# A change to a kernel

A Trainium2 kernel in raw Bass. Each change is traced through the code before it is run; then its result is given, and at the end why.

## The kernel

This version passes the check below. Parts that the changes do not touch are left out, as marked.

~~~python
import concourse.bass as bass
from concourse import mybir
from contextlib import ExitStack
F32 = mybir.dt.float32
F32R = mybir.dt.float32r
BF16 = mybir.dt.bfloat16
I32 = mybir.dt.int32
U32 = mybir.dt.uint32
U16 = mybir.dt.uint16
ACT = mybir.ActivationFunctionType
ALU = mybir.AluOpType
P = 128
# ... lines 13 to 15 left out
        self.N, self.D = x.shape
        self.E = src.shape[0]
        self.KD = self.D // P
        self.H = self.D // 2
        self.R = self.D + 8
# ... lines 21 to 23 left out
        self.EP = -(-self.E // (4 * P)) * 2
        self.ET = 2 * self.EP
# ... lines 26 to 29 left out
def repeat(row):
    return row.rearrange("(k n) -> k n", k=1).to_broadcast([P, row.shape[0]])
def edge_tables(nc, s, io, keep, mk, pieces):
    ctx = ExitStack()
    with ctx:
        def sb(name, shape, dt=F32):
            return ctx.enter_context(nc.sbuf_tensor("tb_" + name, shape, dt))
        def sem(name):
            return mk.enter_context(nc.semaphore("tb_" + name))
        ET, A = s.ET, s.A
# ... lines 40 to 57 left out
        rows_in = sem("rows_in")
# ... lines 59 to 61 left out
        w_lo = sem("w_lo")
# ... lines 63 to 69 left out
        with nc.Block() as block:
# ... lines 71 to 110 left out
            def _(dve):
# ... lines 112 to 129 left out
                def split_lo(n):
                    _w, hi, lo = pieces[n]
                    dve.wait_ge(w_hi, n + 1)
                    nc.vector.tensor_tensor(lo, stage[:, n % 2, :], hi.bitcast(F32), ALU.subtract).then_inc(w_lo, 1)
# ... lines 134 to 146 left out
                weights = keep.weights[:, :].rearrange("p (a v) -> p a v", v=4)
# ... lines 148 to 156 left out
            def _(act):
                for n, (_w, hi, _lo) in enumerate(pieces):
                    act.wait_ge(w_in[n % 2], 16 * (n // 2 + 1))
                    nc.scalar.copy(hi, stage[:, n % 2, :]).then_inc(w_hi, 1)
# ... lines 161 to 164 left out
                nc.scalar.activation(roots[:, :, :], counts[:, :, :], ACT.Sqrt).then_inc(std_ready, 1)
# ... lines 166 to 176 left out
def conv1(nc, s, io, keep, mk):
    ctx = ExitStack()
    with ctx:
        def sb(name, shape, dt=F32):
            return ctx.enter_context(nc.sbuf_tensor("c1_" + name, shape, dt))
        def sem(name):
            return mk.enter_context(nc.semaphore("c1_" + name))
        D, H, KD, NT, LAST, R = s.D, s.H, s.KD, s.NT, s.LAST, s.R
# ... lines 185 to 199 left out
        eps = sb("eps", [P, 1])
# ... lines 201 to 216 left out
        added = sem("added")
# ... lines 218 to 223 left out
        rows = lambda t: P if not isinstance(t, int) or t < NT - 1 else LAST
        block_rows = lambda ap, t: ap[bass.ds(t * P, rows(t)), :]
        MAIN = NT - 3
        with nc.Block() as block:
            @block.sync
            def _(sp):
                def loads(t, par):
                    sp.wait_ge(normed, t + 1)
                    sp.dma_start(xt[0:rows(t), par, :], block_rows(io.x, t)).then_inc(x_in[par], 16)
                    sp.wait_ge(y_ready, t + 1)
                    sp.dma_start(pt[0:rows(t), par, :], block_rows(io.pe, t)).then_inc(pe_in[par], 16)
                def clear(t):
                    sp.dma_start(block_rows(io.sums, t), zeros[0:rows(t), 0:D]).then_inc(cleared, 16)
# ... lines 237 to 248 left out
                for i in range(2):
                    spare = slice(s.N + i * P, s.N + (i + 1) * P)
                    sp.dma_start(io.g[spare, :], zeros[:, :]).then_inc(cleared, 16)
                    sp.dma_start(io.sums[spare, :], zeros[:, 0:D]).then_inc(cleared, 16)
# ... lines 253 to 256 left out
            def _(pool):
                for v, n in ((normed, 2), (y_ready, 2), (transposed, 2), (lo_ready, 2), (products, 4),
                             (u_ready, 2), (added, 2), (squared, 2), (sq_added, 1),
                             (u_out[0], 32), (u_out[1], 32), (ranked, 1)):
                    pool.sem_inc(v, n)
# ... lines 262 to 265 left out
                pool.memset(eps[:, :], EPS).then_inc(ready, 1)
                pool.wait_ge(ready, 1)
                def add_squares(t, n):
                    pool.wait_ge(sq_added, t + 1)
                    pool.wait_ge(squared, t + 3)
                    pool.sem_inc(pool_gate, 1)
                    pool.tensor_tensor(keep.acc2[0:n, :], keep.acc2[0:n, :], sq[0:n, :], ALU.add).then_inc(sq_added, 1)
# ... lines 273 to 277 left out
            def _(act):
                def norm(t, par):
                    act.wait_ge(ln_dve, 4 * t + 2)
                    nc.scalar.activation(small[:, par, 0:1], mv[:, par, 1:2], ACT.Sqrt, bias=eps[:, 0:1]).then_inc(std_ready, 1)
                    act.wait_ge(transposed, t + 1)
                    act.wait_ge(ln_dve, 4 * t + 4)
                    nc.scalar.activation(y[:, par, :], xt[:, par, :], ACT.Identity, scale=small[:, par, 1:2],
                                         bias=small[:, par, 2:3]).then_inc(normed, 1)
                def split_hi(t, par):
                    act.wait_ge(transposed, t + 3)
                    act.wait_ge(products, 2 * t + 2)
                    nc.scalar.copy(y_hi[:, par, :, :], ps_t[par][:, :, :]).then_inc(hi_ready, 1)
                def store_and_square(t, par):
                    act.wait_ge(u_ready, 2 * t + 4)
                    for to in (io.u, io.g):
                        act.dma_start(block_rows(to, t), ut[0:rows(t), par, :]).then_inc(u_out[par], 16)
# ... lines 294 to 313 left out
            def _(dve):
                def norm_constants(t, par, use):
                    dve.wait_ge(x_in[par], 16 * use)
                    nc.vector.bn_stats(stats[:, par, 0, :], xt[:, par, 0:H])
                    nc.vector.bn_stats(stats[:, par, 1, :], xt[:, par, H:D]).then_inc(ln_dve, 1)
                    dve.wait_ge(ln_dve, 4 * t + 1)
                    dve.sem_inc(dve_gate, 1)
                    nc.vector.bn_aggr(mv[:, par, :], stats[:, par, :, :]).then_inc(ln_dve, 1)
                    dve.wait_ge(std_ready, t + 1)
                    nc.vector.reciprocal(small[:, par, 1:2], small[:, par, 0:1]).then_inc(ln_dve, 1)
                    dve.wait_ge(ln_dve, 4 * t + 3)
                    nc.vector.tensor_scalar(small[:, par, 2:3], mv[:, par, 0:1], small[:, par, 1:2], -1.0,
                                            ALU.mult, ALU.mult).then_inc(ln_dve, 1)
                def add_positions(t, par, use):
                    dve.wait_ge(pe_in[par], 16 * use)
                    dve.wait_ge(normed, t + 3)
                    nc.vector.tensor_tensor(y[:, par, :], y[:, par, :], pt[:, par, :], ALU.add).then_inc(y_ready, 1)
                def split_lo(t, par):
                    dve.wait_ge(hi_ready, t + 1)
                    nc.vector.tensor_tensor(y_lo[:, par, :, :], ps_t[par][:, :, :], y_hi[:, par, :, :].bitcast(F32),
                                            ALU.subtract).then_inc(lo_ready, 1)
                def evacuate(t, par, use):
                    dve.wait_ge(u_out[par], 32 * use + 32)
                    dve.wait_ge(squared, t + 1)
                    dve.wait_ge(added, t + 1)
                    nc.vector.tensor_tensor(ut[:, par, D:D + 4], keep.weights[:, bass.ds(4 * t, 4)],
                                            keep.one[:, 0:1].to_broadcast([P, 4]), ALU.mult)
                    for h in range(2):
                        dve.wait_ge(products, 2 * t + h + 5)
                        nc.vector.tensor_scalar(ut[:, par, h * H:(h + 1) * H], ps_u[h][:, :], keep.dinv[:, bass.ds(t, 1)],
                                                None, ALU.mult).then_inc(u_ready, 1)
                    n = rows(t)
                    dve.wait_ge(u_ready, 2 * t + 4)
                    dve.wait_ge(added, t + 2)
                    nc.vector.scalar_tensor_tensor(out=keep.acc[0:n, :], in0=ut[0:n, par, 0:D], scalar=ut[0:n, par, D + 3:D + 4],
                                                   in1=keep.acc[0:n, :], op0=ALU.mult, op1=ALU.add).then_inc(added, 1)
# ... lines 350 to 374 left out
                dve.wait_ge(ranked, s.ET + 1)
# ... lines 376 to 395 left out
            def _(pe):
# ... lines 397 to 402 left out
                def multiply(t, par):
                    pe.wait_ge(lo_ready, t + 3)
                    for h in range(2):
                        pe.wait_ge(u_ready, 2 * t + h + 1)
                        at = slice(h * H, (h + 1) * H)
                        for k in range(KD):
                            hi, lo = y_hi[:, par, k, :], y_lo[:, par, k, :]
                            nc.tensor.matmul(ps_u[h][:, :], hi, keep.w_hi[:, k, at], start=k == 0, stop=False)
                            nc.tensor.matmul(ps_u[h][:, :], hi, keep.w_lo[:, k, at], start=False, stop=False)
                            r = nc.tensor.matmul(ps_u[h][:, :], lo, keep.w_hi[:, k, at], start=False, stop=k == KD - 1)
# ... lines 413 to 415 left out
                with pe.Fori(0, MAIN // 2) as it:
                    for par in range(2):
                        t = 2 * it + par
                        transposes(t + 1, 1 - par)
                        multiply(t, par)
                for t in range(MAIN, NT):
# ... lines 422 to 428 stand in the diff
        def sb(name, shape, dt=F32):
# ... lines 430 to 436 stand in the diff
        NB = 4
        z = sb("z", [P, NB, R])
        z_b = [z[:, b, 0:D] for b in range(NB)]
        if layer == 1:
            msg, sums = z_b, [sb(f"sums{b}", [P, R]) for b in range(NB)]
        else:
            msg = [sb(f"msg{b}", [P, D])[:, :] for b in range(NB)]
            sums = [sb(f"sums{b}", [P, D]) for b in range(2)] + [keep.acc, keep.acc2]
        same = sb("same", [P, 2, 2, 2 * P])
        g_idx = sb("g_idx", [P, NB], I32)
        a_idx = sb("a_idx", [P, NB], I32)
        eps = sb("eps", [P, 1])
# ... lines 449 to 456 stand in the diff
        w_lo = sem("w_lo")
        z_in = [sem(f"z_in{b}") for b in range(NB)]
        idx_step = sem("idx_step")
        pool_gate = sem("pool_gate")
        times_a = sem("times_a")
        scaled = sem("scaled")
        msg_ready = sem("msg_ready")
        same_ready = sem("same_ready")
        summed = sem("summed")
        sums_ready = sem("sums_ready")
# ... lines 467 to 473 stand in the diff
        offset = bass.IndirectOffsetOnAxis
# ... lines 475 to 482 stand in the diff
                        for j in range(2):
# ... lines 484 to 494 stand in the diff
                        pool.memset(sums[b][:, D:W], 0.0)
                pool.memset(eps[:, :], EPS).then_inc(ready, 1)
                pool.wait_ge(ready, 1)
                def gather_rows(k, b, pair, n):
                    if layer == 1:
                        pool.wait_ge(summed, pair + 1)
                    else:
                        pool.wait_ge(msg_ready, k + 1)
                    pool.sem_inc(pool_gate, 1)
                    pool.tensor_copy(g_idx[:, b:b + 1], keep.src_idx[:, bass.ds(k, 1)]).then_inc(idx_step, 1)
                    pool.wait_ge(idx_step, n + 1)
                    pool.sem_inc(pool_gate, 1)
                    pool.indirect_dma_start(z[:, b, :], None, source, offset(ap=g_idx[:, b:b + 1], axis=0),
                                            bounds_check=s.N - 1, oob_is_err=False).then_inc(z_in[b], 16)
                def add_to_target(q, par, use, n):
# ... lines 510 to 514 left out
                    if not isinstance(q, int) or q >= 1:
                        for i in range(2):
                            pool.wait_ge(sums_out[2 * (1 - par) + i], 16 * (use + par))
                    for i in range(2):
                        b = 2 * par + i
                        pool.wait_ge(sums_ready, 2 * q + i + 5)
                        pool.sem_inc(pool_gate, 1)
                        pool.indirect_dma_start(target, offset(ap=a_idx[:, b:b + 1], axis=0), sums[b][:, :], None,
                                                compute_op=ALU.add).then_inc(sums_out[b], 16)
# ... lines 524 to 530 left out
                with pool.Fori(0, EP // 2 - 2) as it:
# ... lines 532 to 535 left out
                gather_pair(EP - 1, 1, 3 * EP - 5)
                add_to_target(EP - 3, 1, EP // 2 - 2, 3 * EP - 3)
                add_to_target(EP - 2, 0, EP // 2 - 1, 3 * EP - 2)
                add_to_target(EP - 1, 1, EP // 2 - 1, 3 * EP - 1)
                for b in range(NB):
                    pool.wait_ge(sums_out[b], 16 * (EP // 2))
                if layer == 1:
                    pool.wait_ge(summed, EP + 2)
                    with pool.Fori(0, EP // 2) as it:
# ... lines 545 to 550 stand in the diff
                            pool.sem_inc(pool_gate, 1)
                            pool.indirect_dma_start(z[:, b, :], None, target,
                                                    offset(ap=g_idx[:, b:b + 1], axis=0)).then_inc(z_in[b], 16)
            @block.scalar
            def _(act):
# ... lines 556 to 562 stand in the diff
                def evacuate(q, par, use):
                    act.wait_ge(summed, q + 3)
                    for i in range(2):
                        b = 2 * par + i
                        if not isinstance(q, int) or q >= 2:
                            act.wait_ge(sums_out[b], 16 * use)
                        nc.scalar.copy(sums[b][:, 0:D], ps[par][i][:, :, :].rearrange("p a n -> p (a n)")).then_inc(sums_ready, 1)
                def pair(q, par):
                    if layer == 2:
# ... lines 572 to 583 left out
                pair(EP - 1, 1)
                evacuate(EP - 2, 0, EP // 2 - 1)
                evacuate(EP - 1, 1, EP // 2 - 1)
                if layer == 1:
                    act.wait_ge(w_lo, first_pair[-1] + 2)
                    with act.Fori(0, EP // 2) as it:
                        for b in range(NB):
                            k = NB * it + b
                            act.wait_ge(z_in[b], 16 * it + (8 * EP + 16))
                            act.wait_ge(added, k + 3)
                            nc.scalar.activation(sq[:, b % 2, :], z[:, b, 0:D], ACT.Square,
                                                 scale=z[:, b, D + 1:D + 2]).then_inc(squared, 1)
            @block.vector
# ... lines 597 to 609 stand in the diff
                    nc.vector.tensor_tensor(var, var, t, ALU.subtract).then_inc(bn_step, 1)
# ... lines 611 to 628 stand in the diff
                    dve.wait_ge(times_a, k + 1)
                    nc.vector.scalar_tensor_tensor(out=msg[b], in0=msg[b], scalar=z[:, b, D:D + 1],
                                                   in1=keep.bn_b[:, :], op0=ALU.mult, op1=ALU.add).then_inc(scaled, 1)
                def equality(q, par):
                    dve.wait_ge(summed, q + 1)
                    for i in range(2):
                        r = nc.vector.tensor_scalar(same[:, par, i, :], keep.dst_row[:, bass.ds(2 * P * q, 2 * P)],
                                                    keep.dst_col[:, bass.ds(2 * q + i, 1)], None, ALU.is_equal)
                    r.then_inc(same_ready, 1)
                def pair(q, par, use):
                    equality(q, par)
                    if layer == 2:
                        for i in range(2):
                            message(2 * q + i, 2 * par + i, use)
                def split(n, k, use):
                    w, hi, lo = weights[n]
                    j, rows_w = use[0], stage[:, use[0], 0:w.shape[1]]
                    dve.wait_ge(w_in[j], 16 * use[1])
                    nc.vector.tensor_scalar(hi[:, bass.ds(k, 1), :].rearrange("p k n -> p (k n)"), rows_w, 1.0, None,
                                            ALU.mult).then_inc(w_hi, 1)
                    dve.wait_ge(w_hi, k + (first_pair[n] + 1))
                    nc.vector.tensor_tensor(lo[:, bass.ds(k, 1), :].rearrange("p k n -> p (k n)"), rows_w,
                                            hi[:, bass.ds(k, 1), :].rearrange("p k n -> p (k n)").bitcast(F32),
                                            ALU.subtract).then_inc(w_lo, 1)
                for n in range(len(weights)):
                    with dve.Fori(0, chunks[n] // 2) as it:
# ... lines 655 to 657 left out
                if first_pair[-1] < EP:
                    with dve.Fori(0, (EP - first_pair[-1]) // 2) as it:
                        for j in range(2):
                            pair(2 * it + (first_pair[-1] + j), j, it + (first_pair[-1] // 2 + 1))
                if layer == 1:
                    with dve.Fori(0, EP // 2) as it:
                        for b in range(NB):
# ... lines 665 to 683 stand in the diff
                        for i in range(2):
                            pe.wait_ge(z_in[2 * par + i], 16 * use)
                    else:
                        pe.wait_ge(msg_ready, 2 * q + 6)
                    pe.wait_ge(sums_ready, 2 * q + 2)
                    for j in range(2):
                        for h in range(2):
                            for i in range(2):
                                r = nc.tensor.matmul(ps[par][j][:, h, :], same[:, par, i, j * P:(j + 1) * P],
                                                     msg[2 * par + i][:, h * H:(h + 1) * H], start=i == 0, stop=i == 1)
                    r.then_inc(summed, 1)
# ... lines 695 to 700 stand in the diff
        def sb(name, shape, dt=F32):
            return ctx.enter_context(nc.sbuf_tensor("c2_" + name, shape, dt))
        def sem(name):
            return mk.enter_context(nc.semaphore("c2_" + name))
        D, H, KD, KF, F, NT, LAST = s.D, s.H, s.KD, s.KF, s.F, s.NT, s.LAST
        EX = 8
# ... lines 707 to 709 left out
        y_hi = sb("y_hi", [P, KD, P], F32R)
        y_lo = sb("y_lo", [P, KD, P], F32R)
        x2 = sb("x2", [P, 2, D])
        xn = sb("xn", [P, D])
        x_parts = sb("x_parts", [P, KD, 2, P], F32R)
# ... lines 715 to 718 left out
        rw_f = xn[:, 0:KD * EX].rearrange("p (k e) -> p k e", e=EX)
        rw = sb("rw", [P, KD, 2, EX], F32R)
        fb2_f = x2[0:3 * EX, 0, :]
        fb2 = sb("fb2", [3 * EX, D], F32R)
# ... lines 723 to 728 left out
        fold = sb("fold", [2 * EX, EX])
# ... lines 730 to 739 left out
        mid = sb("mid", [3 * EX, 3])
# ... lines 741 to 749 left out
        rows_in = sem("rows_in")
        rest_in = sem("rest_in")
        set_up = sem("set_up")
# ... lines 753 to 787 left out
        rows = lambda t: P if not isinstance(t, int) or t < NT - 1 else LAST
        block_rows = lambda ap, t: ap[bass.ds(t * P, rows(t)), :]
        MAIN = NT - 5
        with nc.Block() as block:
            @block.sync
            def _(sp):
                def loads(t, par):
                    sp.wait_ge(y_tr, t + 1)
                    sp.dma_start(ht[0:rows(t), par, :], block_rows(io.g, t)[:, 0:D]).then_inc(h_in[par], 16)
                    sp.wait_ge(y_ready, t + 1)
                    sp.dma_start(et[0:rows(t), par, :], block_rows(io.sums, t)).then_inc(e_in[par], 16)
                    sp.wait_ge(res, 2 * t + 2)
                    sp.dma_start(xt[0:rows(t), par, :], block_rows(io.x, t)).then_inc(x_in[par], 16)
                def store(t, par):
                    sp.wait_ge(out_ready, 2 * t + 4)
# ... lines 803 to 815 stand in the diff
                        t = 2 * it + 1 + i
                        loads(t + 2, 1 - i)
                        store(t - 1, i)
                for t in range(MAIN + 1, NT + 1):
                    if t + 2 < NT:
                        loads(t + 2, t % 2)
# ... lines 822 to 825 left out
            def _(pool):
                for v, n in ((y_ready, 2), (y_tr, 2), (conv, 2), (biased, 2), (res, 4), (x_tr, 1), (up, 1), (m_tr, 1), (routed, 1),
                             (down, 2), (out_ready, 2), (out_sent[0], 16), (out_sent[1], 16)):
                    pool.sem_inc(v, n)
# ... lines 830 to 834 left out
                def root(t):
                    pool.wait_ge(ln_dve, 4 * t + 2)
                    pool.sem_inc(pool_gate, 1)
                    pool.tensor_tensor(small[:, 0:1], mv[:, 1:2], half_p[:, 1:2], ALU.add).then_inc(pw, 1)
                    pool.wait_ge(pw, 2 * t + 1)
                    pool.sem_inc(pool_gate, 1)
# ... lines 841 to 844 left out
            def _(act):
                def y_split_hi(t):
                    act.wait_ge(y_tr, t + 3)
                    act.wait_ge(conv, 2 * t + 2)
                    nc.scalar.copy(y_hi[:, :, :], ps_t[:, :, :]).then_inc(y_hi_ready, 1)
                def norm(t, par):
                    act.wait_ge(x_tr, t + 1)
                    act.wait_ge(ln_dve, 4 * t + 4)
                    nc.scalar.activation(xn[:, :], x2[:, par, :], ACT.Identity, scale=small[:, 2:3],
                                         bias=small[:, 3:4]).then_inc(xn_ready, 1)
                def x_split_hi(t):
                    act.wait_ge(x_tr, t + 2)
                    act.wait_ge(up, t + 1)
                    nc.scalar.copy(x_hi, ps_t[:, :, :]).then_inc(x_hi_ready, 1)
                def route_and_gelu(t):
                    act.wait_ge(routed, t + 1)
                    act.wait_ge(parts_ready, t + 1)
                    nc.scalar.copy(both[:, :], ps_both).then_inc(both_ready, 1)
# ... lines 863 to 866 left out
                def m_split_hi(t):
                    act.wait_ge(m_tr, t + 2)
                    act.wait_ge(down, 2 * t + 2)
                    nc.scalar.copy(gate_t[:, :], ps_g).then_inc(gate_ready, 1)
                    nc.scalar.copy(m_hi[:, :, :], ps_m[:, :, :]).then_inc(m_hi_ready, 1)
                act.wait_ge(set_up, 1)
# ... lines 873 to 883 left out
                with act.Fori(0, MAIN // 2) as it:
# ... lines 885 to 890 left out
                    step(t, t % 2)
                    if t + 1 < NT:
                        y_split_hi(t + 1)
                    if t < NT:
                        norm(t, t % 2)
            @block.vector
# ... lines 897 to 919 stand in the diff
                    nc.vector.tensor_tensor(ht[:, par, :], ht[:, par, :], keep.bn_a[:, :], ALU.mult).then_inc(bn_dve, 1)
                    dve.wait_ge(bn_dve, 3 * t + 1)
                    nc.vector.scalar_tensor_tensor(out=ht[:, par, :], in0=ht[:, par, :], scalar=dinv, in1=keep.bn_b[:, :],
                                                   op0=ALU.mult, op1=ALU.add).then_inc(bn_dve, 1)
                    dve.wait_ge(bn_dve, 3 * t + 2)
                    nc.vector.tensor_scalar(ht[:, par, :], ht[:, par, :], 0.0, keep.dinv2[:, bass.ds(t, 1)],
                                            ALU.max, ALU.mult).then_inc(bn_dve, 1)
                    dve.wait_ge(e_in[par], 16 * use)
                    dve.wait_ge(bn_dve, 3 * t + 3)
                    nc.vector.scalar_tensor_tensor(out=ht[:, par, :], in0=et[:, par, :], scalar=dinv,
                                                   in1=ht[:, par, :], op0=ALU.mult, op1=ALU.add).then_inc(y_ready, 1)
                def y_split_lo(t):
                    dve.wait_ge(y_hi_ready, t + 1)
                    nc.vector.tensor_tensor(y_lo[:, :, :], ps_t[:, :, :], y_hi[:, :, :].bitcast(F32),
                                            ALU.subtract).then_inc(y_lo_ready, 1)
                def residual(t, par, use, h):
                    at = slice(h * H, (h + 1) * H)
                    if h == 0:
                        dve.wait_ge(out_sent[par], 16 * use)
                        dve.wait_ge(x_in[par], 16 * use)
                    dve.wait_ge(conv, 2 * t + h + 3)
                    nc.vector.tensor_tensor(x2[:, par, at], ps_u[h][:, :], keep.b2[:, at], ALU.add).then_inc(biased, 1)
                    dve.wait_ge(biased, 2 * t + h + 3)
                    nc.vector.scalar_tensor_tensor(out=x2[:, par, at], in0=x2[:, par, at], scalar=0.0, in1=xt[:, par, at],
                                                   op0=ALU.max, op1=ALU.add).then_inc(res, 1)
# ... lines 945 to 948 left out
                def norm_constants(t):
                    dve.wait_ge(ln_dve, 4 * t + 1)
                    dve.sem_inc(dve_gate, 1)
                    nc.vector.bn_aggr(mv[:, :], stats[:, :, :]).then_inc(ln_dve, 1)
                    dve.wait_ge(pw, 2 * t + 2)
                    nc.vector.tensor_tensor(small[:, 2:3], small[:, 1:2], keep.one[:, 0:1], ALU.mult).then_inc(ln_dve, 1)
                    dve.wait_ge(ln_dve, 4 * t + 3)
                    nc.vector.tensor_scalar(small[:, 3:4], mv[:, 0:1], small[:, 2:3], -1.0,
                                            ALU.mult, ALU.mult).then_inc(ln_dve, 1)
                def x_split_lo(t):
                    dve.wait_ge(x_hi_ready, t + 1)
                    nc.vector.tensor_tensor(x_lo, ps_t[:, :, :], x_hi.bitcast(F32),
                                            ALU.subtract).then_inc(x_lo_ready, 1)
                def route(t):
# ... lines 963 to 966 left out
                    dve.sem_inc(dve_gate, 1)
                    nc.vector.max(top[:, :], logit[:, :]).then_inc(route_dve, 1)
                    dve.wait_ge(route_dve, base + 2)
                    dve.sem_inc(dve_gate, 1)
                    nc.vector.max_index(top_i[:, :], top[:, :], logit[:, :])
                    nc.vector.tensor_tensor(diff[:, :], top[:, 0:1], top[:, 1:2], ALU.subtract).then_inc(route_dve, 1)
# ... lines 973 to 976 left out
                    nc.vector.tensor_scalar(prob[:, 1:2], th[:, :], -0.5, 0.5, ALU.mult, ALU.add).then_inc(route_dve, 1)
# ... lines 978 to 983 left out
                    nc.vector.tensor_tensor(gate[:, 0, :], pick[:, 0, :], pick[:, 1, :], ALU.add).then_inc(route_dve, 1)
                    dve.wait_ge(route_dve, base + 6)
                    dve.wait_ge(m_tr, t + 1)
                    nc.vector.tensor_tensor(gate3[:, 0:2, :], gate[:, :, :].to_broadcast([P, 2, EX]),
                                            keep.zero[:, 0:1].unsqueeze(2).to_broadcast([P, 2, EX]),
                                            ALU.add).then_inc(route_dve, 1)
                    dve.wait_ge(route_dve, base + 7)
                    nc.vector.tensor_tensor(gate3[:, 2, :], gate[:, 0, :], gate3[:, 0, :].bitcast(F32), ALU.subtract)
                def hidden(t):
                    dve.wait_ge(m_tr, t + 1)
                    dve.wait_ge(up, t + 2)
                    nc.vector.tensor_tensor(hid[:, :], ps_f[:, :], keep.fb1[:, :], ALU.add).then_inc(hid_bias, 1)
                def gated(t):
                    dve.wait_ge(hid_gelu, t + 1)
                    hid_e = hid[:, :].rearrange("p (e f) -> p e f", e=EX)
                    nc.vector.tensor_tensor(hid_e, hid_e, gate[:, 0, :].unsqueeze(2).to_broadcast([P, EX, F // EX]),
                                            ALU.mult).then_inc(hid_ready, 1)
                def m_split_lo(t):
                    dve.wait_ge(m_hi_ready, t + 1)
                    nc.vector.tensor_tensor(m_lo[:, :, :], ps_m[:, :, :], m_hi[:, :, :].bitcast(F32),
                                            ALU.subtract).then_inc(m_lo_ready, 1)
                def output(t, par):
                    dve.wait_ge(xn_ready, t + 1)
                    for h in range(2):
                        at = slice(h * H, (h + 1) * H)
                        dve.wait_ge(down, 2 * t + h + 3)
# ... lines 1010 to 1015 stand in the diff
                y_split_lo(1)
                norm_constants(0)
                def step_a(t):
                    x_split_lo(t - 1)
                def step_b(t):
                    route(t - 1)
# ... lines 1022 to 1024 left out
                with dve.Fori(0, MAIN // 2) as it:
                    for i in range(2):
                        t, par = 2 * it + 1 + i, 1 - i
                        use = it + 1 + i
                        step_a(t)
                        conv_input(t + 1, 1 - par, it + 2)
                        residual(t, par, use, 0)
# ... lines 1032 to 1051 left out
            def _(pe):
# ... lines 1053 to 1071 left out
                def conv2(t, h, k0, k1):
                    at = slice(h * H, (h + 1) * H)
# ... lines 1074 to 1081 left out
                def router_and_up(t):
# ... lines 1083 to 1091 left out
                    for k in range(KD):
                        if k == 2:
                            pe.wait_ge(both_ready, t + 1)
                            nc.tensor.matmul(ps_r, both[:, 0:P], fold[:, :], start=True, stop=False)
                            nc.tensor.matmul(ps_r, both[:, P:2 * P], fold[:, :], start=False, stop=True).then_inc(routed, 1)
# ... lines 1097 to 1099 left out
                def m_transposes(t):
                    pe.wait_ge(hid_ready, t + 1)
                    nc.tensor.transpose(ps_g, gate3[:, :, :].rearrange("p v e -> p (v e)").bitcast(F32), keep.ident[:, :])
                    for k in range(KF):
                        r = nc.tensor.transpose(ps_m[:, k, :], hid[:, k * P:(k + 1) * P], keep.ident[:, :])
                    r.then_inc(m_tr, 1)
                def down_half(t, h):
                    at = slice(h * H, (h + 1) * H)
                    if h == 0:
                        pe.wait_ge(gate_ready, t + 1)
                    pe.wait_ge(out_ready, 2 * t + h + 1)
                    nc.tensor.matmul(ps_v[h][:, :], gate_t[:, :], fb2[:, at], start=True, stop=False)
                    if h == 0:
                        pe.wait_ge(m_lo_ready, t + 1)
                    for k in range(KF):
# ... lines 1115 to 1125 stand in the diff
                        x_transposes(t - 1)
                        conv2(t, 0, 0, KD)
                        router_and_up(t - 1)
                        conv2(t, 1, 0, KD - 3)
                        m_transposes(t - 1)
                        conv2(t, 1, KD - 3, KD)
                        down_half(t - 1, 0)
                        y_transposes(t + 1, i)
                        down_half(t - 1, 1)
                for t in range(MAIN + 1, NT + 1):
                    x_transposes(t - 1)
                    if t < NT:
                        conv2(t, 0, 0, KD)
                    router_and_up(t - 1)
                    if t < NT:
                        conv2(t, 1, 0, KD - 3)
# ... lines 1142 to 1150 left out
def build(nc, x, src, dst, pe, w1, b1, gamma, beta, w2, b2, rwt, f1t, fb1, f2t, fb2, out):
    s = Shapes(x, src, f1t)
    io, keep = Names(), Names()
    io.x, io.src, io.dst, io.pe, io.b1, io.gamma, io.beta = x, src, dst, pe, b1, gamma, beta
    io.b2, io.rwt, io.fb1, io.fb2, io.out = b2, rwt, fb1.rearrange("e f -> (e f)"), fb2, out
    io.u = nc.dram_tensor("u_rows", (s.N, s.R), F32, kind="Internal").ap()
    io.g = nc.dram_tensor("g_rows", (s.N + 2 * P, s.R), F32, kind="Internal").ap()
    io.sums = nc.dram_tensor("sums_rows", (s.N + 2 * P, s.D), F32, kind="Internal").ap()
    with ExitStack() as every, ExitStack() as mk:
        def sb(stack, name, shape, dt=F32, side=None):
            return stack.enter_context(nc.sbuf_tensor(name, shape, dt, side=side))
        keep.ident = sb(every, "ident", [P, P])
        keep.one = sb(every, "one", [P, 1])
        keep.zero = sb(every, "zero", [P, 1])
        keep.iota_e = sb(every, "iota_e", [P, 8])
        keep.dinv2 = sb(every, "dinv2", [P, s.A])
        keep.dinv = sb(every, "dinv", [P, s.A])
        with ExitStack() as edges:
            keep.ones = sb(edges, "ones", [P, P])
            keep.weights = sb(edges, "weights", [P, 4 * s.A])
            keep.dst_row = sb(edges, "dst_row", [P, s.EPAD], U16)
            keep.dst_col = sb(edges, "dst_col", [P, s.ET])
# ... lines 1173 to 1179 stand in the diff
            keep.w_lo = sb(every, "w_lo", [P, s.KD, s.D], F32R, side="right")
            with ExitStack() as ranks:
                keep.earlier = sb(ranks, "earlier", [P, 2, 2 * P])
                keep.spare = sb(ranks, "spare", [P, 2, s.ET])
                edge_tables(nc, s, io, keep, mk,
                            [(w1[k * P:(k + 1) * P, :], keep.w_hi[:, k, :], keep.w_lo[:, k, :]) for k in range(s.KD)])
                conv1(nc, s, io, keep, mk)
            keep.f1_hi = sb(every, "f1_hi", [P, s.KD, s.F], F32R, side="right")
            keep.f1_lo = sb(every, "f1_lo", [P, s.KD, s.F], F32R, side="right")
            keep.f2_hi = sb(every, "f2_hi", [P, s.KF, s.D], F32R, side="right")
            keep.f2_lo = sb(every, "f2_lo", [P, s.KF, s.D], F32R, side="right")
            keep.bn_a = sb(every, "bn_a", [P, s.D], side="right")
# ... lines 1192 to 1198 stand in the diff
        conv2_ffn(nc, s, io, keep, mk)
def positions(n, d):
    import numpy as np
    pos = np.arange(n, dtype=np.float32)[:, None]
    div = np.exp(np.arange(0, d, 2, dtype=np.float32) * np.float32(-np.log(10000.0) / d))
    angle = pos * div
# ... lines 1205 to 1232 left out
~~~

## The check

Each version is built for the chip and then run in the instruction-level simulator with its race detector on. The run must end, and the outputs must be finite and agree with the reference within bounds. A version can fail by a data race, a semaphore race, a deadlock, NaN or inf, wrong values, a read of memory that it has not written, or a refusal by the build. The simulator fills memory that was never written with NaN and refuses most reads of bytes that still belong to an earlier tile.

## Change 1, to the kernel above

~~~diff
--- before.py
+++ after.py
@@ -422,7 +422,7 @@
                     if t + 1 < NT:
                         transposes(t + 1, (t + 1) % 2)
                     multiply(t, t % 2)
-def message_sums(nc, s, layer, io, keep, mk, weights, rows):
+def message_sums(nc, s, layer, io, keep, mk, weights, vectors):
     ctx = ExitStack()
     tag = f"m{layer}_"
     with ctx:
@@ -430,7 +430,7 @@
             return ctx.enter_context(nc.sbuf_tensor(tag + name, shape, dt))
         def sem(name):
             return mk.enter_context(nc.semaphore(tag + name))
-        D, H, EP, R = s.D, s.H, s.EP, s.R
+        D, H, KD, EP, R = s.D, s.H, s.KD, s.EP, s.R
         W = R if layer == 1 else D
         target = io.g if layer == 1 else io.sums
         source = io.u if layer == 1 else io.g
@@ -449,8 +449,14 @@
         stage = sb("stage", [P, 2, D]) if layer == 1 else None
         sq = stage
         ps = [[ctx.enter_context(nc.psum_tensor(f"{tag}ps{j}{i}", [P, 2, H], F32)) for i in range(2)] for j in range(2)]
+        row_sums = ps[0][0][0:1, :, :]
+        if layer == 2:
+            mean, var, t = (sb(name, [P, KD])[:, :] for name in ("mean", "var", "t"))
+            bn = sb("bn", [P, 2, KD])
+            ps_sums = ps[1][0][:, 0, 0:2 * KD]
+            bn_rows = [ps[0][n][:, :, :].rearrange("p a n -> p (a n)") for n in range(2)]
         ready = sem("ready")
-        rows_in = sem("rows_in")
+        vectors_in = sem("vectors_in")
         col_sums = sem("col_sums")
         w_in = [sem(f"w_in{i}") for i in range(2)]
         w_hi = sem("w_hi")
@@ -467,7 +473,12 @@
         sums_out = [sem(f"sums_out{b}") for b in range(NB)]
         squared = sem("squared")
         added = sem("added")
+        shared = sem("shared")
+        row_ready = sem("row_ready")
         bn_step = sem("bn_step")
+        diagonal = sem("diagonal")
+        spread = sem("spread")
+        bn_ready = sem("bn_ready")
         chunks = [w.shape[0] // P for w, _hi, _lo in weights]
         first_pair = [sum(chunks[:n]) for n in range(len(chunks) + 1)]
         assert first_pair[-1] <= EP
@@ -475,8 +486,8 @@
         with nc.Block() as block:
             @block.sync
             def _(sp):
-                for row, t in rows:
-                    sp.dma_start(t[:, :], repeat(row)).then_inc(rows_in, 16)
+                for vector, to in vectors:
+                    sp.dma_start(to[:, :], vector.rearrange("(k p) -> p k", p=P)).then_inc(vectors_in, 16)
                 sp.wait_ge(ready, 1)
                 for n, (w, _hi, _lo) in enumerate(weights):
                     with sp.Fori(0, chunks[n] // 2) as it:
@@ -484,11 +495,11 @@
                             k = 2 * it + j
                             sp.wait_ge(w_lo, k + (first_pair[n] + 1))
                             sp.dma_start(stage[:, j, 0:w.shape[1]], w[bass.ds(k * P, P), :]).then_inc(w_in[j], 16)
-                if rows:
-                    sp.wait_ge(rows_in, 16 * len(rows))
+                if vectors:
+                    sp.wait_ge(vectors_in, 16 * len(vectors))
             @block.gpsimd
             def _(pool):
-                for v, n in ((summed, 2), (sums_ready, 4), (added, 4), (msg_ready, 4), (w_lo, 2)):
+                for v, n in ((summed, 2), (sums_ready, 4), (added, 4), (shared, 4), (msg_ready, 4), (w_lo, 2)):
                     pool.sem_inc(v, n)
                 if layer == 1:
                     for b in range(NB):
@@ -545,6 +556,7 @@
                         for b in range(NB):
                             k = NB * it + b
                             pool.wait_ge(added, k + 1)
+                            pool.wait_ge(shared, k + 1)
                             pool.sem_inc(pool_gate, 1)
                             pool.tensor_copy(g_idx[:, b:b + 1], keep.dst_idx[:, bass.ds(k, 1)]).then_inc(idx_step, 1)
                             pool.wait_ge(idx_step, k + (3 * EP + 1))
@@ -556,7 +568,9 @@
                 act.wait_ge(ready, 1)
                 if layer == 2:
                     act.wait_ge(bn_step, 4)
-                    nc.scalar.activation(msg[2], msg[2], ACT.Sqrt, bias=eps[:, 0:1]).then_inc(bn_step, 1)
+                    nc.scalar.activation(var, var, ACT.Sqrt, bias=eps[:, 0:1]).then_inc(bn_step, 1)
+                    act.wait_ge(spread, 1)
+                    nc.scalar.copy(keep.bn_a[:, :], bn_rows[0]).then_inc(bn_ready, 1)
                 def relu(k, b):
                     act.wait_ge(scaled, k + 1)
                     nc.scalar.activation(msg[b], msg[b], ACT.Relu, scale=z[:, b, D:D + 1]).then_inc(msg_ready, 1)
@@ -597,13 +611,9 @@
             def _(dve):
                 dve.wait_ge(ready, 1)
                 if layer == 2:
-                    mean, t, var = msg[0], msg[1], msg[2]
                     dve.wait_ge(col_sums, 1)
-                    for j in range(2):
-                        at = slice(j * H, (j + 1) * H)
-                        nc.vector.tensor_single_scalar(mean[:, at], ps[0][0][:, j, :], 1.0 / s.N, ALU.mult)
-                        r = nc.vector.tensor_single_scalar(var[:, at], ps[0][1][:, j, :], 1.0 / s.N, ALU.mult)
-                    r.then_inc(bn_step, 1)
+                    nc.vector.tensor_single_scalar(mean, ps_sums[:, 0:KD], 1.0 / s.N, ALU.mult)
+                    nc.vector.tensor_single_scalar(var, ps_sums[:, KD:2 * KD], 1.0 / s.N, ALU.mult).then_inc(bn_step, 1)
                     dve.wait_ge(bn_step, 1)
                     nc.vector.tensor_tensor(t, mean, mean, ALU.mult).then_inc(bn_step, 1)
                     dve.wait_ge(bn_step, 2)
@@ -611,18 +621,21 @@
                     dve.wait_ge(bn_step, 3)
                     nc.vector.tensor_single_scalar(var, var, 0.0, ALU.max).then_inc(bn_step, 1)
                     dve.wait_ge(bn_step, 5)
-                    nc.vector.reciprocal(t, var)
-                    nc.vector.tensor_tensor(mean, mean, keep.b1[:, :], ALU.add).then_inc(bn_step, 1)
+                    nc.vector.reciprocal(t, var).then_inc(bn_step, 1)
                     dve.wait_ge(bn_step, 6)
-                    nc.vector.tensor_tensor(keep.bn_a[:, :], keep.bn_a[:, :], t, ALU.mult).then_inc(bn_step, 1)
+                    nc.vector.tensor_tensor(bn[:, 0, :], keep.gamma[:, :], t, ALU.mult).then_inc(bn_step, 1)
                     dve.wait_ge(bn_step, 7)
-                    nc.vector.tensor_tensor(t, keep.bn_a[:, :], mean, ALU.mult)
-                    nc.vector.tensor_tensor(keep.b1[:, :], keep.bn_a[:, :], keep.b1[:, :], ALU.mult).then_inc(bn_step, 1)
+                    nc.vector.tensor_tensor(t, bn[:, 0, :], mean, ALU.mult).then_inc(bn_step, 1)
                     dve.wait_ge(bn_step, 8)
-                    nc.vector.tensor_tensor(keep.bn_b[:, :], keep.bn_b[:, :], t, ALU.subtract).then_inc(bn_step, 1)
+                    nc.vector.tensor_tensor(bn[:, 1, :], keep.beta[:, :], t, ALU.subtract).then_inc(bn_step, 1)
                     dve.wait_ge(bn_step, 9)
-                    nc.vector.tensor_tensor(keep.bn_b[:, :], keep.bn_b[:, :], keep.b1[:, :], ALU.add).then_inc(bn_step, 2)
-                    dve.wait_ge(bn_step, 11)
+                    for n in range(2):
+                        for k in range(KD):
+                            nc.vector.tensor_scalar(msg[n][:, k * P:(k + 1) * P], keep.ident[:, :], bn[:, n, k:k + 1], None,
+                                                    ALU.mult).then_inc(diagonal, 1)
+                    dve.wait_ge(spread, 2)
+                    nc.vector.tensor_copy(keep.bn_b[:, :], bn_rows[1]).then_inc(bn_ready, 1)
+                    dve.wait_ge(bn_ready, 2)
                 def message(k, b, use):
                     dve.wait_ge(z_in[b], 16 * use)
                     nc.vector.tensor_tensor(msg[b], z[:, b, 0:D], keep.bn_a[:, :], ALU.mult).then_inc(times_a, 1)
@@ -665,19 +678,30 @@
                             k = NB * it + b
                             dve.wait_ge(z_in[b], 16 * it + (8 * EP + 16))
                             dve.wait_ge(added, k + 4)
-                            nc.vector.scalar_tensor_tensor(out=keep.acc[:, :], in0=z[:, b, 0:D], scalar=z[:, b, D + 2:D + 3],
-                                                           in1=keep.acc[:, :], op0=ALU.mult, op1=ALU.add)
+                            if b == NB - 1:
+                                nc.vector.scalar_tensor_tensor(out=keep.acc[:, :], in0=z[:, b, 0:D],
+                                                               scalar=z[:, b, D + 2:D + 3], in1=keep.acc[:, :],
+                                                               op0=ALU.mult, op1=ALU.add)
                             dve.wait_ge(squared, k + 1)
                             nc.vector.tensor_tensor(keep.acc2[:, :], keep.acc2[:, :], sq[:, b % 2, :], ALU.add).then_inc(added, 1)
+                    dve.wait_ge(row_ready, 1)
+                    dve.wait_ge(added, s.ET + 4)
+                    nc.vector.tensor_tensor(keep.acc[0:1, :], keep.acc[0:1, :], row_sums.rearrange("p a n -> p (a n)"), ALU.add)
             @block.tensor
             def _(pe):
                 if layer == 2:
-                    for t, n in ((keep.acc, 0), (keep.acc2, 1)):
-                        for j in range(2):
-                            r = nc.tensor.matmul(ps[0][n][:, j, :], keep.ones[:, :], t[:, j * H:(j + 1) * H],
-                                                 start=True, stop=True)
+                    for n, acc in enumerate((keep.acc, keep.acc2)):
+                        for k in range(KD):
+                            r = nc.tensor.matmul(ps_sums[:, n * KD + k:n * KD + k + 1], acc[:, k * P:(k + 1) * P],
+                                                 keep.ones[:, 0:1], start=True, stop=True)
                     r.then_inc(col_sums, 1)
-                    pe.wait_ge(bn_step, 1)
+                    for n in range(2):
+                        for k in range(KD):
+                            pe.wait_ge(diagonal, n * KD + k + 1)
+                            r = nc.tensor.matmul(bn_rows[n][:, k * P:(k + 1) * P], keep.ones[:, :],
+                                                 msg[n][:, k * P:(k + 1) * P], start=True, stop=True)
+                        r.then_inc(spread, 1)
+                    pe.wait_ge(bn_ready, 2)
                 def pair(q, par, use):
                     pe.wait_ge(same_ready, q + 1)
                     if layer == 1:
@@ -695,6 +719,27 @@
                 with pe.Fori(0, EP // 2) as it:
                     for par in range(2):
                         pair(2 * it + par, par, it + 1)
+                def share(k, b, use, first=False, last=False):
+                    if b < NB - 1:
+                        pe.wait_ge(z_in[b], 16 * use)
+                        for h in range(2):
+                            r = nc.tensor.matmul(row_sums[:, h, :], z[:, b, D + 2:D + 3], z[:, b, h * H:(h + 1) * H],
+                                                 start=first, stop=last)
+                        if b == NB - 2:
+                            r.then_inc(shared, 2)
+                        else:
+                            r.then_inc(shared, 1)
+                if layer == 1:
+                    pe.wait_ge(sums_ready, 2 * EP + 4)
+                    for b in range(NB):
+                        share(b, b, EP // 2 + 1, first=b == 0)
+                    with pe.Fori(1, EP // 2 - 1) as it:
+                        for b in range(NB):
+                            share(NB * it + b, b, it + (EP // 2 + 1))
+                    for b in range(NB):
+                        share(s.ET - NB + b, b, EP, last=b == NB - 2)
+                    pe.wait_ge(shared, s.ET + 4)
+                    pe.sem_inc(row_ready, 1)
 def conv2_ffn(nc, s, io, keep, mk):
     ctx = ExitStack()
     with ctx:
@@ -803,13 +848,13 @@
                     sp.dma_start(block_rows(io.out, t), x2[0:rows(t), par, :]).then_inc(out_sent[par], 16)
                 sp.wait_ge(ready, 1)
                 loads(0, 0)
-                loads(1, 1)
                 for row, t in ((io.b2, keep.b2), (io.fb1, keep.fb1)):
                     n = row.shape[0]
                     sp.dma_start(t[:, :], row.rearrange("(k n) -> k n", k=1).to_broadcast([P, n])).then_inc(rows_in, 16)
                 sp.dma_start(rw_f, io.rwt.rearrange("(k p) e -> p k e", p=P)).then_inc(rest_in, 16)
                 for i in range(3):
                     sp.dma_start(fb2_f[i * EX:(i + 1) * EX, :], io.fb2).then_inc(rest_in, 16)
+                loads(1, 1)
                 loads(2, 0)
                 with sp.Fori(0, MAIN // 2) as it:
                     for i in range(2):
@@ -897,23 +942,6 @@
             def _(dve):
                 dve.wait_ge(ready, 1)
                 nc.vector.memset(mv[:, :], 0.0).then_inc(set_up, 1)
-                dve.wait_ge(rest_in, 64)
-                nc.vector.tensor_copy(rw[:, :, 0, :], rw_f)
-                nc.vector.tensor_single_scalar(mid[:, 1:2], mid[:, 0:1], float(EX) - 0.5, ALU.is_gt)
-                nc.vector.tensor_single_scalar(mid[:, 2:3], mid[:, 0:1], float(2 * EX) - 0.5, ALU.is_lt)
-                nc.vector.tensor_copy(fb2[:, :], fb2_f).then_inc(set_up, 1)
-                nc.vector.tensor_tensor(fold[:, :], keep.ident[0:2 * EX, 0:EX], keep.ident[0:2 * EX, EX:2 * EX], ALU.add)
-                dve.wait_ge(set_up, 2)
-                nc.vector.tensor_tensor(rw[:, :, 1, :], rw_f, rw[:, :, 0, :].bitcast(F32), ALU.subtract)
-                nc.vector.tensor_tensor(mid[:, 1:2], mid[:, 1:2], mid[:, 2:3], ALU.mult)
-                nc.vector.tensor_tensor(fb2_f, fb2_f, fb2[:, :].bitcast(F32), ALU.subtract).then_inc(set_up, 1)
-                dve.wait_ge(set_up, 3)
-                nc.vector.tensor_scalar(mid[:, 2:3], mid[:, 1:2], -1.0, 1.0, ALU.mult, ALU.add)
-                nc.vector.tensor_single_scalar(fb2_f, fb2_f, mid[:, 1:2], ALU.mult).then_inc(set_up, 1)
-                dve.wait_ge(set_up, 4)
-                nc.vector.scalar_tensor_tensor(out=fb2[:, :], in0=fb2[:, :].bitcast(F32), scalar=mid[:, 2:3], in1=fb2_f,
-                                               op0=ALU.mult, op1=ALU.add).then_inc(set_up, 1)
-                dve.wait_ge(rows_in, 32)
                 def conv_input(t, par, use):
                     dinv = keep.dinv[:, bass.ds(t, 1)]
                     dve.wait_ge(h_in[par], 16 * use)
@@ -1010,6 +1038,23 @@
                         nc.vector.tensor_tensor(x2[:, par, at], ps_v[h][:, :], x2[:, par, at], ALU.add).then_inc(out_ready, 1)
                 conv_input(0, 0, 1)
                 y_split_lo(0)
+                dve.wait_ge(rest_in, 64)
+                nc.vector.tensor_copy(rw[:, :, 0, :], rw_f)
+                nc.vector.tensor_single_scalar(mid[:, 1:2], mid[:, 0:1], float(EX) - 0.5, ALU.is_gt)
+                nc.vector.tensor_single_scalar(mid[:, 2:3], mid[:, 0:1], float(2 * EX) - 0.5, ALU.is_lt)
+                nc.vector.tensor_copy(fb2[:, :], fb2_f).then_inc(set_up, 1)
+                nc.vector.tensor_tensor(fold[:, :], keep.ident[0:2 * EX, 0:EX], keep.ident[0:2 * EX, EX:2 * EX], ALU.add)
+                dve.wait_ge(set_up, 2)
+                nc.vector.tensor_tensor(rw[:, :, 1, :], rw_f, rw[:, :, 0, :].bitcast(F32), ALU.subtract)
+                nc.vector.tensor_tensor(mid[:, 1:2], mid[:, 1:2], mid[:, 2:3], ALU.mult)
+                nc.vector.tensor_tensor(fb2_f, fb2_f, fb2[:, :].bitcast(F32), ALU.subtract).then_inc(set_up, 1)
+                dve.wait_ge(set_up, 3)
+                nc.vector.tensor_scalar(mid[:, 2:3], mid[:, 1:2], -1.0, 1.0, ALU.mult, ALU.add)
+                nc.vector.tensor_single_scalar(fb2_f, fb2_f, mid[:, 1:2], ALU.mult).then_inc(set_up, 1)
+                dve.wait_ge(set_up, 4)
+                nc.vector.scalar_tensor_tensor(out=fb2[:, :], in0=fb2[:, :].bitcast(F32), scalar=mid[:, 2:3], in1=fb2_f,
+                                               op0=ALU.mult, op1=ALU.add).then_inc(set_up, 1)
+                dve.wait_ge(rows_in, 32)
                 conv_input(1, 1, 1)
                 residual(0, 0, 1, 0)
                 residual(0, 0, 1, 1)
@@ -1115,11 +1160,11 @@
                         r = three(ps_v[h][:, :], m_hi[:, k, :], m_lo[:, k, :], keep.f2_hi[:, k, at], keep.f2_lo[:, k, at],
                                   False, k == KF - 1)
                     r.then_inc(down, 1)
-                pe.wait_ge(set_up, 5)
                 y_transposes(0, 0)
                 conv2(0, 0, 0, KD)
                 conv2(0, 1, 0, KD)
                 y_transposes(1, 1)
+                pe.wait_ge(set_up, 5)
                 with pe.Fori(0, MAIN // 2) as it:
                     for i in range(2):
                         t = 2 * it + 1 + i
@@ -1173,7 +1218,8 @@
             keep.src_idx = sb(edges, "src_idx", [P, s.ET], I32)
             keep.dst_idx = sb(edges, "dst_idx", [P, s.ET], I32)
             keep.add_idx = sb(edges, "add_idx", [P, s.ET], I32)
-            keep.b1 = sb(edges, "b1", [P, s.D])
+            keep.gamma = sb(edges, "gamma", [P, s.KD])
+            keep.beta = sb(edges, "beta", [P, s.KD])
             keep.acc = sb(edges, "acc", [P, s.D])
             keep.acc2 = sb(edges, "acc2", [P, s.D])
             keep.w_hi = sb(every, "w_hi", [P, s.KD, s.D], F32R, side="right")
@@ -1192,7 +1238,7 @@
             keep.bn_b = sb(every, "bn_b", [P, s.D], side="right")
             message_sums(nc, s, 1, io, keep, mk,
                          [(w2, keep.w_hi, keep.w_lo), (f1t, keep.f1_hi, keep.f1_lo), (f2t, keep.f2_hi, keep.f2_lo)],
-                         [(gamma, keep.bn_a), (beta, keep.bn_b), (b1, keep.b1)])
+                         [(gamma, keep.gamma), (beta, keep.beta)])
             message_sums(nc, s, 2, io, keep, mk, [], [])
         keep.b2 = sb(every, "b2", [P, s.D])
         keep.fb1 = sb(every, "fb1", [P, s.F])
~~~

### Trace

1. The diff in order.
- `message_sums` signature and names: `rows` becomes `vectors`, and `KD` is read.
- New names: `row_sums` (row 0 of `ps[0][0]`); in layer 2 `mean`, `var`, `t`, `bn`, `ps_sums` (in `ps[1][0]`) and `bn_rows` (`ps[0][0]`, `ps[0][1]`).
- New semaphores: `vectors_in`, `shared`, `row_ready`, `diagonal`, `spread`, `bn_ready`.
- SP: gamma and beta are loaded as `[P, KD]`.
- Pool: `shared` starts at 4 and gates the second gathers.
- ACT and DVE, layer 2: the constants are formed per feature, then spread to rows.
- DVE, layer 1: `acc` is updated only for `b == NB - 1`, and a final add on row 0 is new.
- PE: column sums with N=1, the diagonal matmuls, and `share`.
- `conv2_ffn`: the weight set-up moves later on DVE, `loads(1, 1)` later on SP, `set_up >= 5` later on PE.
- `build`: `keep.b1` (D words) gives way to `gamma` and `beta` (KD words each).

2. Does `share` run over the right z tiles? Edge gathers fill each buffer EP/2 times, so the first target tile in buffer b completes at 16*(EP/2+1), the passing code's `8 * EP + 16`. The first trip passes `EP // 2 + 1`. Loop trip it=1 passes EP/2+2. The last group, it=EP/2-1, passes EP. Groups 0, 1..EP/2-2 and EP/2-1 make EP/2 groups of four, which is ET tiles.

3. Can a gather overwrite z while PE reads it? `shared` starts at 4. Tile 0 gives 5, tile 1 gives 6, tile 2 gives 8, tile 3 nothing. Gather 4 waits for 5, gather 5 for 6, gather 6 for 7 (met only by the jump to 8), gather 7 for 8. Each wait for b<3 needs the previous read of that buffer. For b=3 PE reads nothing, and `added` still covers DVE and ACT. A middle round repeats this four higher. The total is 4+4*(EP/2) = ET+4, exactly what `pe.wait_ge(shared, s.ET + 4)` asks. The increment sits on the h=1 matmul, and the Trainium skill's tensor-engine page says matmuls complete in program order, so it covers h=0 too.

4. Can these waits form a cycle? Gathers 0 to 3 need `shared` of at most 4, the initial value. PE first waits `sums_ready >= 2 * EP + 4`: 4 initial plus two per pair, reached once ACT has evacuated every pair. ACT does not wait for `share` there. Every later gather needs an earlier share only. No cycle. The same wait also ends all ACT reads of `ps[0][0]` before `row_sums` is written.

5. Does `start=first` on both halves spoil the accumulation? At b=0 h=0 starts, then h=1 starts. The Trainium skill's PSUM page says a first matmul clears the written bits of its whole 2 KiB bank in that quadrant. With H=256 both halves would share a bank: h=1's start would clear h=0's bits, and tile 1 would overwrite tile 0's h=0 sum. With H=512 each half fills its own bank. The shape is not printed.
The code gives evidence. `[P, 2, H]` and the printed matmuls of width H would be needless splits at D=512, where one 512-column matmul fits. `bn_stats` is also split into two H pieces. Four such tensors at D=1024 take 4*2=8 banks, exactly the memory. D=768 is excluded, since h=1 would span bytes 1536 to 3072 and cross a bank. The reading H=512 is strongly favoured; there the two starts clear separate banks and the sums stand. This remains an inference.

6. Is the final sum complete? `acc` keeps b=3 tiles per partition and `row_sums` holds weighted sums of b=0,1,2 across partitions. DVE waits `row_ready` and `added >= s.ET + 4` (4 plus ET). It adds PSUM row 0 to `acc[0:1]`, with only one PSUM input. Layer 2 sums `acc` over partitions, so adding into row 0 is right. The stop is on the last tile with b=2, the last one PE uses. The layer's `Block` ends before layer 2 starts; its end barrier is builder behaviour not printed, but before the change `acc2`'s last unawaited write crossed the same boundary.

7. Are the layer 2 statistics laid out consistently? `acc[:, k*P:(k+1)*P]` as stationary with `ones[:, 0:1]` gives `[P, 1]`: feature k*P+p on partition p, column k. Gamma's `"(k p) -> p k"` matches. Each of the 16 matmuls is a whole group, so clearing bits (not data) for its neighbours does no harm. The gamma load has 4-byte runs; the DMA page calls that one descriptor per element, slow but legal, and 1024 is far below 65,535. SP waits for 32, both loads.

8. `bn_step` by hand: mean/var 1, square 2, subtract 3, max 4, ACT Sqrt 5, reciprocal 6, `bn[:, 0]` 7, product 8, `bn[:, 1]` 9. Each consumer waits for the preceding number. The old bias terms were -a*(mean+b1)+a*b1, so b1 cancels and its removal changes nothing. `t` is no longer assigned in the printed PE or DVE bodies, so the closures find it; the unprinted lines there predate the name.

9. Does spreading race? `ident` times `bn[:, n, k:k+1]` is a diagonal block; 16 `diagonal` increments match waits 1 to 16. Ones times the diagonal gives every row bn of column j. ACT reads `ps[0][0]` after `spread >= 1` while PE writes `ps[0][1]`, a different bank. DVE reads `ps[0][1]` after 2. PE waits `bn_ready >= 2` before pair matmuls reuse these banks. DVE overwrites `msg[0]` only after `spread >= 2`, and reads `bn_a` only after `bn_ready >= 2`. `ps_sums` was read before `bn_step` 1, which precedes every diagonal. `acc` is reused for sums only after `summed`, behind the PE column sums in PE order.

10. Does the moved set-up hang `conv2_ffn`? SP issues 16+48=64 of `rest_in` after `loads(0, 0)` with no further wait. DVE runs `conv_input(0)`, then `y_split_lo(0)`, which needs PE's `y_transposes(0, 0)`; PE no longer waits for `set_up` 5 first, so that cycle is avoided. The set-up then reaches 5, `conv_input(1)` follows, and PE's `y_transposes(1, 1)` and the wait for 5 can pass. ACT needs only the printed `set_up >= 1`; its lines 873 to 883 are left out.

11. Are the staging views still safe? `fb2_f` lies in `x2` slot 0, `rw_f` in `xn`. `residual(0, 0, ...)` writes `x2` later on DVE, with `conv_input(1)` and its waits between. ACT `norm(0)` writes `xn` after `ln_dve`, which comes only after the set-up on DVE. `rows_in >= 32` precedes the first use of `keep.b2` and `keep.fb1`. PE uses `rw`, `fold` and `fb2` only after 5. Initial `y_tr`, `y_ready` and `res` let `loads(1, 1)` go at its new place.

12. Space falls by nearly D words per partition in `edges`. Layer 2 gains only small tiles. Operands are legal: no Pool access to PSUM, and outputs stay in one bank.

13. The riskiest new access is the two-half accumulation in `row_sums`. It holds when each half has its own bank, as the `[P, 2, H]` layout indicates; otherwise the values would be wrong. Reuse of z is closed by `pool.wait_ge(shared, k + 1)`. The forecast is a pass, with wrong values as the remaining risk.

Verdict before the run: it passes the check (chance of passing: 82 in 100).

### Result

The version was refused by the build.

~~~text
ValueError: Your last dimension for in_gamma ap.ap=[[1, 128], [128, 8]] isn't contiguous! This results in O(n) DMAs for 1 element each. Fix or silence with `dma_start(..., allow_slow_non_contiguous=True)` or `with nc.allow_non_contiguous_dma(reason=...)`, which add [1, 1] padding
  line 1276, in kernel: build(nc, *args)
  line 1239, in build: message_sums(nc, s, 1, io, keep, mk,
  line 487, in message_sums: @block.sync
  line 490, in _: sp.dma_start(to[:, :], vector.rearrange("(k p) -> p k", p=P)).then_inc(vectors_in, 16)
~~~

## Trying a fix

The build refuses the new SP load of `gamma`: the source pattern is `[[1, 128], [128, 8]]`. In `vector.rearrange("(k p) -> p k", p=P)`, p steps 1 and has 128 values, while k comes last, steps 128 and has KD = 8 values. Thus no two elements of the last dimension are adjacent, and the load becomes 1024 one-element runs. `beta` takes the same line and would be refused next. Step 7 of the trace saw the 4-byte runs but took them as accepted. A repair can read both vectors with p last and still hand the DVE one feature per partition. Silencing the refusal would leave the runs in place. Loading `[KD, P]` rows and turning them with a matmul against `keep.ident` keeps the per-feature arithmetic of the change; the bank of `ps_sums` has free columns for the result.

~~~diff
--- before.py
+++ after.py
@@ -454,5 +454,5 @@
             mean, var, t = (sb(name, [P, KD])[:, :] for name in ("mean", "var", "t"))
             bn = sb("bn", [P, 2, KD])
-            ps_sums = ps[1][0][:, 0, 0:2 * KD]
+            ps_sums = ps[1][0][:, 0, 0:4 * KD]
             bn_rows = [ps[0][n][:, :, :].rearrange("p a n -> p (a n)") for n in range(2)]
         ready = sem("ready")
@@ -488,5 +488,5 @@
             def _(sp):
                 for vector, to in vectors:
-                    sp.dma_start(to[:, :], vector.rearrange("(k p) -> p k", p=P)).then_inc(vectors_in, 16)
+                    sp.dma_start(to[:, :], vector.rearrange("(k p) -> k p", p=P)).then_inc(vectors_in, 16)
                 sp.wait_ge(ready, 1)
                 for n, (w, _hi, _lo) in enumerate(weights):
@@ -624,9 +624,9 @@
                     nc.vector.reciprocal(t, var).then_inc(bn_step, 1)
                     dve.wait_ge(bn_step, 6)
-                    nc.vector.tensor_tensor(bn[:, 0, :], keep.gamma[:, :], t, ALU.mult).then_inc(bn_step, 1)
+                    nc.vector.tensor_tensor(bn[:, 0, :], ps_sums[:, 2 * KD:3 * KD], t, ALU.mult).then_inc(bn_step, 1)
                     dve.wait_ge(bn_step, 7)
                     nc.vector.tensor_tensor(t, bn[:, 0, :], mean, ALU.mult).then_inc(bn_step, 1)
                     dve.wait_ge(bn_step, 8)
-                    nc.vector.tensor_tensor(bn[:, 1, :], keep.beta[:, :], t, ALU.subtract).then_inc(bn_step, 1)
+                    nc.vector.tensor_tensor(bn[:, 1, :], ps_sums[:, 3 * KD:4 * KD], t, ALU.subtract).then_inc(bn_step, 1)
                     dve.wait_ge(bn_step, 9)
                     for n in range(2):
@@ -691,4 +691,7 @@
             def _(pe):
                 if layer == 2:
+                    for n, vector in enumerate((keep.gamma, keep.beta)):
+                        nc.tensor.matmul(ps_sums[:, (n + 2) * KD:(n + 3) * KD], vector[:, :], keep.ident[0:KD, 0:KD],
+                                         start=True, stop=True)
                     for n, acc in enumerate((keep.acc, keep.acc2)):
                         for k in range(KD):
@@ -1219,6 +1222,6 @@
             keep.dst_idx = sb(edges, "dst_idx", [P, s.ET], I32)
             keep.add_idx = sb(edges, "add_idx", [P, s.ET], I32)
-            keep.gamma = sb(edges, "gamma", [P, s.KD])
-            keep.beta = sb(edges, "beta", [P, s.KD])
+            keep.gamma = sb(edges, "gamma", [s.KD, P])
+            keep.beta = sb(edges, "beta", [s.KD, P])
             keep.acc = sb(edges, "acc", [P, s.D])
             keep.acc2 = sb(edges, "acc2", [P, s.D])
~~~

Both sources become `[[128, 8], [1, 128]]`, contiguous in the last dimension. The two added matmuls precede the one that raises `col_sums`, so the DVE reads finished columns, and each DVE instruction has one PSUM input. `ps_sums` grows to 32 columns of one bank, free until the pairs begin. The two vectors take 256 words per partition against the 1024 that `b1` freed. The remaining risk is a fault in the change that the refusal hid, or a left-out line that uses these names. Chance of passing: 83 in 100.

The patched version passed the check.

The patched version passed, though it was not run on a chip. The run confirms that the build takes the `[KD, P]` loads and that the values stay within bounds; no run tested the two added matmuls or the layout apart. The patch cures the fault and keeps the per-feature arithmetic. It gives up the direct load into per-partition layout: `gamma` and `beta` hold 2 × 128 words per partition instead of 2 × 8, and the PE does two more matmuls. No other printed load needs mending.

## Why change 1 failed

The rule comes from the message: in raw Bass, as here, a `dma_start` whose last dimension is not contiguous is refused unless it is explicitly allowed. The DMA page of the Trainium skill gives the ground: such a dimension lowers to one descriptor per element and should be rearranged. Before the change, `repeat(row)` kept the row's step-1 dimension last, so the check had nothing to refuse.

On a chip. The build refuses this version, so no program exists and nothing reaches a chip.

The trace in hindsight. Step 7 went wrong. It saw "The gamma load has 4-byte runs" and then closed the point as "slow but legal, and 1024 is far below 65,535". The descriptor limit answers a different question, whether a queue completes. That the builder accepts the pattern was assumed. The page's own advice to rearrange such a dimension should have kept the step open.

The printed code gave a hint: `"(k p) e -> p k e"` for `io.rwt` keeps the contiguous e last, while the new load leaves k last. Step 12's "Operands are legal" repeated the omission, since it named only Pool access to PSUM and bank rules. Step 13 then called the `row_sums` accumulation the riskiest new access and left wrong values as the remaining risk; a refusal by the build was not named.

The pattern's counts give D = 1024, so H = 512. That confirms the inference of step 5 that each half of `row_sums` fills its own bank. Steps 3, 9 and 10, on `shared`, `diagonal` and `rest_in`, hold, and the patched version passes with those lines unchanged.

To carry over. When a change replaces a row load with a rearranged vector load, write out the step and count of the last DRAM dimension: in raw Bass one that is not contiguous, as step 128 with count 8 here, is refused by this builder unless explicitly allowed. Loading contiguous rows and transposing on the PE gives the per-partition layout without it.
